# A change to a kernel

A Trainium2 kernel in raw Bass. Each change is traced through the code before it is run; then its result is given, and at the end why.

## The inputs

The reference program's inputs, by name, type and shape:

~~~text
L0_attn_x: float32 [8, 256, 128]
L0_attn_wq: float32 [1024, 128]
L0_attn_w_kv_down: float32 [64, 128]
L0_attn_w_k_up: float32 [1024, 64]
L0_attn_w_v_up: float32 [1024, 64]
L0_attn_wo: float32 [128, 1024]
L0_ffn_gate_w: float32 [128, 8]
L0_ffn_gate_b: float32 [8]
L0_ffn_w1: float32 [8, 128, 512]
L0_ffn_b1: float32 [8, 512]
L0_ffn_w2: float32 [8, 512, 128]
L0_ffn_b2: float32 [8, 128]
~~~

## The kernel

This version passes the check below. Parts that the changes do not touch are left out, as marked.

~~~python
from contextlib import ExitStack
import numpy as np
import concourse.bass as bass
from concourse import mybir
F32 = mybir.dt.float32
F32R = mybir.dt.float32r
BF16 = mybir.dt.bfloat16
I32 = mybir.dt.int32
U32 = mybir.dt.uint32
ALU = mybir.AluOpType
ACT = mybir.ActivationFunctionType
X_AXIS = mybir.AxisListType.X
P = 128
B, S, C = 8, 256, 128
NT = B * S // P
H, HD = 16, 64
HALF = HD // 2
LAT = 64
NG = 4
HPG = H // NG
NP = H // 2
NI = 2 * NG
E, FF = 8, 512
# ... lines 24 to 29 left out
SW = P + S
NQ = 4
TQ = NT // NQ
# ... lines 33 to 44 stand in the diff
FINAL_ORDER = tuple(FINALS.values()) + (7,)
Z_PART = 18
def host_constants():
    f = np.float32
    inv = (f(1.0) / f(10000.0) ** (np.arange(0, HD, 2, dtype=f) / f(HD))).astype(f)
    ang = np.arange(S, dtype=f)[None, :] * np.tile(inv, HPG)[:, None]
# ... lines 51 to 53 left out
    return {
        "c_rot": np.stack([np.concatenate([cos, -sin], 1), np.concatenate([sin, cos], 1)], 1).astype(f),
# ... lines 56 to 58 left out
        "c_expert": np.broadcast_to(e, (P, NT, E)).astype(f),
        "c_excl": np.broadcast_to((e[None, :] < e[:, None]).astype(f), (P, E, E)).copy(),
        "c_incl": np.broadcast_to((e[None, :] <= e[:, None]).astype(f), (P, E, E)).copy(),
        "c_tile": np.broadcast_to(np.arange(NR, dtype=f)[:, None], (P, NR, E)).copy(),
    }
def wait(eng, s, v):
    if not isinstance(v, int) or v > 0:
        eng.wait_ge(s, v)
def build(nc, x, wqT, w_dgT, w_kupT, w_vup, woT, gate_b, w1, b1, w2, b2,
          c_rot, c_ident, c_mask, c_before, c_expert, c_excl, c_incl, c_tile, out):
    with ExitStack() as ctx:
        def sb(name, shape, dt=F32):
            return ctx.enter_context(nc.sbuf_tensor(name, shape, dt))
        def sem(name):
            return ctx.enter_context(nc.semaphore(name))
        bank = [ctx.enter_context(nc.psum_tensor(f"bank{i}", [P, 512], F32)) for i in range(8)]
        s_bank, t_bank, j_bank, w_bank, o_bank, y_bank = bank[0:2], bank[2:4], bank[4], bank[5], bank[6], bank[7]
# ... lines 76 to 80 left out
        x_sb = sb("x_sb", [P, NT, C])
        xn = sb("xn", [P, NT, C])
# ... lines 83 to 85 left out
        rot = sb("rot", [P, 2, 2 * S])
# ... lines 87 to 93 left out
        ones16 = sb("ones16", [P, P], BF16)
# ... lines 95 to 99 left out
        rot_out = sb("rot_out", [P, 2, 2, 2 * S])
        staged = sb("staged", [P, 2, 2, 2, S])
        qk_sb = sb("qk_sb", [P, 2, NP, S])
# ... lines 103 to 109 left out
        ctxT = sb("ctxT", [P, NP, S])
        y_keep = sb("y_keep", [P, LEAD, 2 * C])
        gated = sb("gated", [P, 2 * C])
        res = sb("res", [P, 2, 2 * C])
        wdg = sb("wdg", [C, DW])
        wdg_h = sb("wdg_h", [C, DW], F32R)
        wdg_l = sb("wdg_l", [C, DW], F32R)
# ... lines 117 to 128 left out
        halfneg = sb("halfneg", [P, NT])
        st6 = sb("st6", [P, NT, 6])
# ... lines 131 to 136 stand in the diff
        topf = sb("topf", [P, NT, 2])
        estar = sb("estar", [P, NT])
# ... lines 139 to 150 left out
        wq_in = w1_sb[:, 0:H * HD]
        wkup = w1_sb[:, H * HD:2 * H * HD]
        xsT = sb("xsT", [P, 2, P])
        w1_own = sb("w1_own", [P, 2, FW])
        hidT = sb("hidT", [P, 2, FB, P])
        NC_IN = 5
# ... lines 157 to 164 stand in the diff
        rot_in = sem("rot_in")
        m_in = sem("m_in")
        f_in = sem("f_in")
        fb_in = sem("fb_in")
        zero_ready = sem("zero_ready")
        zero_out = sem("zero_out")
# ... lines 171 to 176 stand in the diff
        xT_low = sem("xT_low")
        wd_high = sem("wd_high")
        wd_low = sem("wd_low")
        wq_high = sem("wq_high")
        wq_low = sem("wq_low")
        wk_high = sem("wk_high")
        wk_low = sem("wk_low")
# ... lines 184 to 186 left out
        latT_done = sem("latT_done")
        latT_high = sem("latT_high")
        latT_low = sem("latT_low")
        lgT_ready = sem("lgT_ready")
# ... lines 191 to 193 left out
        hot_ready = sem("hot_ready")
# ... lines 195 to 198 left out
        scattered = sem("scattered")
        proj_done = sem("proj_done")
# ... lines 201 to 206 stand in the diff
        rden_ready = sem("rden_ready")
        probs_ready = [[sem(f"probs_ready{i}{k}") for k in range(2)] for i in range(2)]
# ... lines 209 to 226 left out
        g_in = [sem(f"g_in{b}") for b in range(B)]
        rows = (slice(0, P), slice(P, SW))
        w_part = [slice(i * S, (i + 1) * S) for i in range(W_PARTS)]
        def program(start, slot, finish, experts):
            start()
            for g in range(B * NP):
                if g == G_LEAD:
                    finish(LEAD - 1)
                    experts()
                slot(g)
# ... lines 237 to 243 stand in the diff
            if g and scaler(g - 1, i, k) != scaler(g, i, k):
                eng.wait_ge(probs_ready[i][k], g)
        def turned_to(u):
            t0, t1 = TURNS[u]
# ... lines 248 to 254 stand in the diff
            return slice(0, QW) if u > 1 else tokens(u)
        def over_tiles(eng, step):
# ... lines 257 to 259 left out
            with eng.Fori(1, NR // 2 - 1) as m:
# ... lines 261 to 265 left out
            return nc.values_load_multi_w_load_instructions(
                tile_e[0:1, bass.ds(first, count)], engines=[engine], min_val=0, max_val=E - 1)[1]
# ... lines 268 to 287 stand in the diff
                    n = slice(*TURNS[u])
                    sp.dma_start(x_sb[:, n, :], xv[:, n, :]).then_inc(x_in[u], 16)
# ... lines 290 to 310 stand in the diff
            def expert_weights(k):
                if k == 0:
                    sp.wait_ge(wq_low, W_PARTS)
                    sp.wait_ge(wk_low, W_PARTS)
                    w1_view = w1_sb[:].rearrange("p (e f) -> p e f", e=E)
                    sp.dma_start(w1_view[:, :, 0:FF], w1.rearrange("e c f -> c e f")).then_inc(f_in, 16)
                    sp.dma_start(w1_view[:, :, FF:FW], b1).then_inc(f_in, 16)
                elif k == 1:
                    for i in range(FB):
                        sp.dma_start(w2_sb[:, i], w2.rearrange("e (k p) c -> k p e c", p=P)[i]).then_inc(f_in, 16)
                else:
                    sp.dma_start(b2_all[:], b2.rearrange("e c -> (e c)").rearrange("(a n) -> a n", a=1)
                                 .broadcast_to([P, E * C])).then_inc(fb_in, 16)
                    sp.wait_ge(zero_ready, 1)
                    sp.dma_start(sorted_x.rearrange("(j p) c -> p j c", p=P),
                                 zeros.unsqueeze(1).broadcast_to([P, NR, C])).then_inc(zero_out, 16)
            def store(k):
                b = FINAL_ORDER[k]
                sp.wait_ge(res_ready, k + 1)
                sp.dma_start(out[b].rearrange("(n p) c -> p n c", p=P),
                             res[:, k % 2].rearrange("p (n c) -> p n c", c=C)).then_inc(out_done[k % 2], 16)
            def load(first, last):
                sp.dma_start(z[:, first:last, :],
                             sorted_x.rearrange("(j p) c -> p j c", p=P)[:, first:last, :]).then_inc(xs_in, 16)
            def slot(g):
                if g in FINALS:
                    store(FINAL_ORDER.index(FINALS[g]))
                if g == G_LEAD - 1:
                    sp.wait_ge(scattered, 16 * NT)
# ... lines 340 to 347 stand in the diff
                if b == B - 1:
                    store(B - 1)
            def experts():
                for q, n in enumerate((slice(0, Z_PART), slice(Z_PART, NR))):
                    sp.wait_ge(g_ready, q + 1)
                    sp.dma_start(sorted_g.rearrange("(j p) c -> p j c", p=P)[:, n, :], z[:, n, :]).then_inc(g_out, 16)
            program(start, slot, finish, experts)
            for i in range(2):
                sp.wait_ge(out_done[i], 16 * B // 2)
        @block.gpsimd
        def _(pool):
# ... lines 359 to 366 stand in the diff
                for i in range(2):
                    for k, c in enumerate(rows):
                        if scaler(g, i, k) == "pool":
                            take_turns(pool, g, i, k)
                            pool.wait_ge(rden_ready, g + 1)
                            wait(pool, probsT_done, 2 * g - 3 + i)
                            pool.tensor_scalar(probs[:, g % 2, i, c], pexp[:, g % 2, i, c], rden[:, g % 2, i, k:k + 1],
                                               1.0, ALU.mult, ALU.mult).then_inc(probs_ready[i][k], 1)
            def scatter(n):
# ... lines 376 to 378 left out
                pool.indirect_dma_start(
                    out=sorted_x, out_offset=bass.IndirectOffsetOnAxis(ap=pos[:, n:n + 1], axis=0),
                    in_=xn[:, n, :], in_offset=None).then_inc(scattered, 16)
# ... lines 382 to 385 left out
                    out=gate[:, n, :], out_offset=None, in_=sorted_g,
                    in_offset=bass.IndirectOffsetOnAxis(ap=pos[:, n:n + 1], axis=0)).then_inc(g_in[n // 2], 16)
# ... lines 388 to 394 stand in the diff
                pool.tensor_tensor(wk_l[:, c], wkup[:, c], wk_h[:, c].bitcast(F32), op=ALU.subtract).then_inc(wk_low, 1)
            def start():
                pool.memset(halfneg[:], -0.5)
                pool.memset(zeros, 0.0).then_inc(zero_ready, 1)
                pool.memset(mask[:, P:2 * P], 0.0).then_inc(zero_ready, 1)
                pool.wait_ge(zero_ready, 2)
                rstd(0)
# ... lines 402 to 425 stand in the diff
                def own_weights(t, i):
                    wait(pool, h_done, t - 1)
                    wait(pool, hid_ready, t - 1)
# ... lines 429 to 439 left out
                scale(G_LEAD + 1)
# ... lines 441 to 447 left out
        def _(dve):
            step = [0]
            def then(ins):
                step[0] += 1
                ins.then_inc(dve_step, 1)
# ... lines 453 to 459 stand in the diff
                dve.wait_ge(scores_done, g + 1)
                wait(dve, exp_done, 2 * g - 2)
                for i in range(2):
                    for k, c in enumerate(rows):
                        t = dve.tensor_tensor_reduce(masked[:, g % 2, i, c], s_bank[i][:, c], mask[:, c], -1.0, -NEG * 1e8,
                                                     ALU.add, ALU.min, negmax[:, g % 2, i, k:k + 1])
# ... lines 466 to 470 left out
            def scale(g):
                for i in range(2):
                    for k, c in enumerate(rows):
                        if scaler(g, i, k) == "vector":
                            take_turns(dve, g, i, k)
                            dve.wait_ge(rden_ready, g + 1)
                            wait(dve, probsT_done, 2 * g - 3 + i)
                            dve.tensor_scalar(probs[:, g % 2, i, c], pexp[:, g % 2, i, c], rden[:, g % 2, i, k:k + 1],
                                              None, ALU.mult).then_inc(probs_ready[i][k], 1)
            def stats(u, first=0, last=TQ):
                tiles = range(*TURNS[u])[first:last]
                dve.wait_ge(x_in[u], 16)
                for n in tiles:
                    m = dve.bn_stats(st6[:, n, :], x_sb[:, n, :])
                then(m)
                for n in tiles:
                    m = dve.bn_aggr(mv[:, n, :], st6[:, n, :])
# ... lines 488 to 493 stand in the diff
                for n in range(*TURNS[u]):
                    dve.tensor_scalar(xn[:, n, :], x_sb[:, n, :], mv[:, n, 0:1], rstd_all[:, n:n + 1],
                                      ALU.subtract, ALU.mult).then_inc(xn_ready, 1)
# ... lines 497 to 505 left out
            def logits(q):
                n = slice(q * TQ, (q + 1) * TQ)
                src = y_bank if q == 0 else w_bank
                dve.wait_ge(lat_copied, q + 1)
                if q == 0:
                    dve.wait_ge(gb_in, 16)
                dve.tensor_tensor(lg[:, n, :], src[:, TQ * LAT:TQ * DW].rearrange("p (n e) -> p n e", e=E),
                                  gb[:].unsqueeze(1).broadcast_to([P, TQ, E]), op=ALU.add).then_inc(lg_ready, 1)
            def best(q):
                dve.wait_ge(lg_ready, q + 1)
                for k in range(q * TQ, (q + 1) * TQ):
                    last = dve.max(top[:, k, :], lg[:, k, :])
                then(last)
            def best_at(q):
                for k in range(q * TQ, (q + 1) * TQ):
                    last = dve.max_index(topi[:, k, :], top[:, k, :], lg[:, k, :])
                then(last)
            def route_hot():
# ... lines 524 to 527 left out
                dve.tensor_copy(hot16[:], hot[:]).then_inc(hot_ready, 1)
# ... lines 529 to 541 left out
            def places():
                then(dve.tensor_tensor(rank[:], rank[:], hot[:], op=ALU.mult))
                then(dve.tensor_reduce(place_f[:], rank[:], X_AXIS, ALU.add))
                dve.tensor_copy(pos[:], place_f[:]).then_inc(pos_ready, 1)
            def tile_experts():
                then(dve.tensor_tensor(cmp[:], cum[0:1, 1, :].unsqueeze(1).broadcast_to([1, NR, E]), ctile[:], op=ALU.is_le))
                then(dve.tensor_reduce(tef[:], cmp[:], X_AXIS, ALU.add))
                dve.tensor_scalar(tile_e[:], tef[:], float(E - 1), None, ALU.min).then_inc(tile_ready, 1)
            def weight_low(s_high, v, lo, hi, whole, k, s_low):
                dve.wait_ge(s_high, v)
                dve.scalar_tensor_tensor(out=lo, in0=whole, scalar=k, in1=hi.bitcast(F32), op0=ALU.mult,
                                         op1=ALU.subtract).then_inc(s_low, 1)
            def query_low(i):
                c = w_part[i]
                weight_low(wq_high, i + 1, wq_l[:, c], wq_h[:, c], wq_in[:, c], HD ** -0.5, wq_low)
            def start():
                dve.memset(ones16[:], 1.0).then_inc(hot_ready, 1)
# ... lines 559 to 561 left out
                normalise(0)
                query_low(0)
# ... lines 564 to 590 stand in the diff
                dve.tensor_copy(y_keep[:, b, :], y_bank[:, 0:2 * C]).then_inc(y_read, 1)
            def finalise(b):
# ... lines 593 to 595 left out
                if b >= LEAD:
                    dve.wait_ge(y_step, NP * b + NP)
                    m = dve.tensor_tensor(gated[:], y_bank[:, 0:2 * C], g2, op=ALU.mult)
                    m.then_inc(y_read, 1)
                    dve.wait_ge(y_read, b + 1)
                else:
                    then(dve.tensor_tensor(gated[:], y_keep[:, b, :], g2, op=ALU.mult))
                wait(dve, out_done[k % 2], 16 * (k // 2))
                dve.tensor_tensor(res[:, k % 2], gated[:], x_sb[:, 2 * b:2 * b + 2, :].rearrange("p n c -> p (n c)"),
                                  op=ALU.add).then_inc(res_ready, 1)
            def slot(g):
                if g % NP == 2 and 0 < g // NP < LEAD:
# ... lines 608 to 656 stand in the diff
                    route_hot()
                if g == COUNT_SLOT + 1:
                    count_tiles()
                if g == COUNT_SLOT + 2:
                    first_tiles()
                if g == COUNT_SLOT + 3:
                    places()
                if g == COUNT_SLOT + 4:
# ... lines 665 to 672 stand in the diff
                else:
                    dve.wait_ge(tile_ready, 1)
            def experts():
                def turned_rows(t, i):
                    dve.wait_ge(xsT_done, t + 1)
                    wait(dve, h_done, t - 1)
                    dve.tensor_copy(xsT[:, i, :], bank[i][:, 0:P]).then_inc(xsT_ready, 1)
# ... lines 680 to 682 left out
                def step_of(t, i):
# ... lines 684 to 687 left out
                    if has(t, 0):
                        dve.wait_ge(e_done, t + 1)
                        dve.tensor_tensor(z[:, bass.ds(t, 1), :].rearrange("p a c -> p (a c)"), bank[6 + i][:, 0:C],
                                          b2_all[:, bass.ds(ids[i] * C, C)], op=ALU.add).then_inc(z_ready, 1)
                turned_rows(0, 0)
                denominators(G_LEAD + 1)
# ... lines 694 to 698 left out
        def _(act):
            def exponentials(g, i):
                act.wait_ge(masked_ready, 2 * g + i + 1)
                for k, c in enumerate(rows):
                    wait(act, probs_ready[i][k], g - 1)
                    e = act.activation(pexp[:, g % 2, i, c], masked[:, g % 2, i, c], ACT.Exp,
                                       bias=negmax[:, g % 2, i, k:k + 1], scale=-1.0,
                                       accum_out=rowsum[:, g % 2, i, k:k + 1])
                e.then_inc(exp_done, 1)
            def scale(g):
                for i in range(2):
                    for k, c in enumerate(rows):
                        if scaler(g, i, k) == "scalar":
                            take_turns(act, g, i, k)
                            act.wait_ge(rden_ready, g + 1)
                            wait(act, probsT_done, 2 * g - 3 + i)
                            act.mul(probs[:, g % 2, i, c], pexp[:, g % 2, i, c],
                                    rden[:, g % 2, i, k:k + 1]).then_inc(probs_ready[i][k], 1)
            def turned_probs(g):
                wait(act, pv_done, g - 1)
# ... lines 719 to 721 left out
            def ctx_out(g):
                act.wait_ge(pv_done, g + 1)
                wait(act, y_step, g + 1 - NP)
                act.copy(ctxT[:, g % NP, :], o_bank[:, 0:S]).then_inc(ctx_ready, 1)
            def turned(u):
                act.wait_ge(xT_done, u + 1)
                act.copy(xnT_h[:, tokens(u)], turned_to(u)).then_inc(xT_high, 1)
            def latents_high(u):
                act.wait_ge(latT_done, u + 1)
                act.copy(latT[0:LAT, tokens(u)], latents_to(u)[0:LAT, :]).then_inc(latT_high, 1)
            def logits_out(u):
                act.wait_ge(latT_done, u + 1)
                wait(act, lat_turned, u - 1)
                act.copy(lgT[LAT:DW, logits_at(u)], latents_to(u)[LAT:DW, :]).then_inc(lgT_ready, 1)
            def latents_copied(q):
                src = y_bank if q == 0 else w_bank
# ... lines 738 to 750 stand in the diff
                act.dma_start(ident[:], c_ident).then_inc(id_in, 16)
                act.dma_start(wkup[:, 0:S], w_kupT[:, 0:S]).then_inc(wk_in[0], 16)
                act.wait_ge(wd_in, 16)
# ... lines 754 to 789 stand in the diff
                more = g + 1 < B * NP and g != G_LEAD
                if more:
                    exponentials(g + 1, 0)
                if g > 1 and g not in (G_LEAD, G_LEAD + 1):
                    ctx_out(g - 2)
                if more:
                    exponentials(g + 1, 1)
                if g == B * NP - 1:
                    ctx_out(g - 1)
# ... lines 799 to 805 stand in the diff
                if g == G_LEAD:
                    ctx_out(g - 2)
                if g == G_LEAD:
                    exponentials(g + 1, 0)
                ctx_out(g - 1)
                if g == G_LEAD:
                    exponentials(g + 1, 1)
                    scale(g + 1)
            def experts():
                def step(t, i):
                    if has(t, 1):
                        act.wait_ge(h_done, t + 2)
                        wait(act, e_done, t)
                        o = 1 - i
                        for k in range(FB):
                            a = act.activation(hidT[:, o, k, :], bank[4 + o][:, k * P:(k + 1) * P], ACT.Gelu,
                                               bias=w1_own[:, o, FF + k:FF + k + 1])
                        a.then_inc(hid_ready, 1)
                over_tiles(act, step)
                for n in (slice(0, Z_PART), slice(Z_PART, NR)):
                    act.wait_ge(z_ready, n.stop)
                    act.activation(z[:, n, :], z[:, n, :], ACT.Silu, scale=float(TOP_K)).then_inc(g_ready, 1)
            program(start, slot, finish, experts)
        @block.tensor
        def _(pe):
            def split_matmul(o, lhs, rhs, start=True, stop=True):
                (lh, ll), (rh, rl) = lhs, rhs
                pe.matmul(o, lh, rh, start=start, stop=False)
# ... lines 834 to 841 stand in the diff
                    c = slice((2 * (n // 2) + half) * P, (2 * (n // 2) + half + 1) * P)
                    o, t = bank_of(m)[:, half * S:(half + 1) * S], slice(b * S, (b + 1) * S)
                    if n % 2 == 0:
                        last = split_matmul(o, (wq_h[:, c], wq_l[:, c]), (xnT_h[:, t], xnT_l[:, t]))
                    else:
                        pe.matmul(o, wk_h[:, c], latT[:, t], start=True, stop=False)
                        last = pe.matmul(o, wk_l[:, c], latT[:, t], start=False, stop=True)
# ... lines 849 to 856 stand in the diff
                for i, r in enumerate(half_rows):
                    m = pe.matmul(s_bank[i][:, 0:P], qk_sb[r, 0, p, 0:P], qk_sb[r, 1, p, 0:P], start=True, stop=True)
                m.then_inc(scores_done, 1)
            def turn(g):
                for i in range(2):
                    wait(pe, probsT_ready, 2 * g + i - 1)
# ... lines 863 to 867 left out
            def values(g):
                b = g // NP
                if g == G_LEAD:
                    pe.wait_ge(z_ready, NR)
                wait(pe, ctx_ready, g)
                pe.wait_ge(probsT_ready, 2 * g + 2)
                for i, r in enumerate(half_rows):
                    pe.matmul(o_bank[r, 0:S], lat_all[:, 2 * b, :], probsT[:, g % 2, i, 0:S], start=True, stop=False)
                for i, r in enumerate(half_rows):
                    m = pe.matmul(o_bank[r, P:S], lat_all[:, 2 * b + 1, :], probsT[:, g % 2, i, S:SW], start=False, stop=True)
                m.then_inc(pv_done, 1)
            def output(g):
                b, p = g // NP, g % NP
                if p == 0:
                    wait(pe, y_read, b)
# ... lines 883 to 889 left out
            def turn_rows(u):
                if u == 2:
                    pe.wait_ge(rope_done, NI)
                elif u > 2:
                    pe.wait_ge(lat_copied, u - 1)
                    pe.wait_ge(lg_ready, u - 1)
                for k, n in enumerate(range(*TURNS[u])):
                    pe.wait_ge(xn_ready, n + 1)
                    t = pe.transpose(turned_to(u)[:, k * P:(k + 1) * P], xn[:, n, :], ident[:])
                t.then_inc(xT_done, 1)
# ... lines 900 to 905 left out
            def turn_latents(q):
                pe.wait_ge(latT_low, q + 2)
                pe.wait_ge(lgT_ready, q + 2)
                if q == 0:
                    pe.wait_ge(eye_ready, 1)
                o = y_bank if q == 0 else w_bank
                for n in range(TQ):
                    k = (TQ * q + n) * P
                    pe.matmul(o[:, n * LAT:(n + 1) * LAT], latT[:, k:k + P], eye2[:], start=True, stop=True)
                for n in range(TQ):
                    m = pe.transpose(o[:, TQ * LAT + n * E:TQ * LAT + (n + 1) * E], lgT[LAT:DW, n * P:(n + 1) * P],
                                     ident[LAT:DW, LAT:DW])
                m.then_inc(lat_turned, 1)
            def count_tokens():
                pe.wait_ge(lat_copied, NQ)
                pe.wait_ge(lg_ready, NQ)
                pe.wait_ge(hot_ready, 3)
                pe.matmul(w_bank[:, 0:NT * E], cbef16[:], hot16[:].rearrange("p n e -> p (n e)"),
                          start=True, stop=False, skip_group_check=True)
                for n in range(NT - 1):
                    pe.matmul(w_bank[:, (n + 1) * E:NT * E].rearrange("p (n e) -> p n e", e=E), ones16[:],
                              hot16[:, n:n + 1, :].broadcast_to([P, NT - 1 - n, E]),
                              start=False, stop=(n == NT - 2), skip_group_check=True)
                for n in range(NT):
                    m = pe.matmul(w_bank[:, NT * E:(NT + 1) * E], ones16[:], hot16[:, n, :], start=False, stop=(n == NT - 1),
                                  skip_group_check=True)
                m.then_inc(cnt_done, 1)
            def value_output_weights(first, last):
                pe.wait_ge(w_in, 32)
                for h in range(first, last):
                    r = half_rows[h % 2]
                    m = pe.matmul(bank[2 + h // 8][r, (h // 2 % 4) * C:(h // 2 % 4 + 1) * C], wv_sb[r, h // 2, :],
# ... lines 938 to 987 stand in the diff
                if g > 1 and g not in (G_LEAD, G_LEAD + 1):
                    output(g - 2)
                if g > 0 and g != G_LEAD:
                    values(g - 1)
                if g >= B * NP - 2:
                    turn(g)
            def turn_tile(t, i):
                wait(pe, xsT_ready, t - 1)
                pe.transpose(bank[i][:, 0:P], z[:, t, :], ident[:]).then_inc(xsT_done, 1)
            def finish(b):
                g = NP * b + NP
                output(g - 2)
                values(g - 1)
                if g == G_LEAD:
                    pe.wait_ge(masked_ready, 2 * G_LEAD + 4)
                    pe.wait_ge(xs_in, 16)
                    turn_tile(0, 0)
                output(g - 1)
# ... lines 1006 to 1012 stand in the diff
                    if has(t, 1):
                        pe.wait_ge(xsT_ready, t + 2)
                        pe.wait_ge(w1_ready, t + 2)
                        wait(pe, hid_ready, t)
                        for k in range(FB):
                            m = pe.matmul(bank[4 + o][:, k * P:(k + 1) * P], w1_own[:, o, k * P:(k + 1) * P], xsT[:, o, :],
# ... lines 1019 to 1024 left out
                    if has(t, 0):
                        e = ids[i]
                        pe.wait_ge(hid_ready, t + 1)
                        if t == 1:
                            pe.wait_ge(xs_in, 32)
                            pe.wait_ge(y_read, LEAD)
                        wait(pe, z_ready, t - 1)
# ... lines 1032 to 1039 left out
def kernel(**inputs):
# ... lines 1041 to 1044 left out
    arrays = {
# ... lines 1046 to 1048 left out
        "w_kupT": np.tile(by_half(g["L0_attn_w_k_up"]), (2, 1)),
# ... lines 1050 to 1066 left out
~~~

## The check

Each version is built for the chip and then run in the instruction-level simulator with its race detector on. The run must end, and the outputs must be finite and agree with the reference within bounds. A version can fail by a data race, a semaphore race, a deadlock, NaN or inf, wrong values, a read of memory that it has not written, or a refusal by the build. The simulator fills memory that was never written with NaN and refuses most reads of bytes that still belong to an earlier tile.

## Change 1, to the kernel above

~~~diff
--- before.py
+++ after.py
@@ -33,12 +33,13 @@
 QW = TQ * P
 DW = LAT + E
 LEAD = 5
+AHEAD = 6
 G_LEAD = LEAD * NP
 TURNS = ((0, 2), (2, 4), (4, 8), (8, 12), (12, 16))
 W_PARTS = NG
-TWO_J = 20
-COUNT_SLOT = 18
-SCATTER_SLOT = 22
+TWO_J = 21
+COUNT_SLOT = 19
+SCATTER_SLOT = 23
 GATHER_SLOT = G_LEAD + 3
 GATHER_ORDER = (10, 11, 0, 1, 2, 3, 12, 13, 4, 5, 6, 7, 8, 9, 14, 15)
 FINALS = {48: 0, 50: 5, 52: 1, 54: 2, 56: 3, 58: 6, 60: 4}
@@ -131,6 +132,8 @@
         mv = sb("mv", [P, NT, 2])
         veps = sb("veps", [P, NT])
         rstd_all = sb("rstd_all", [P, NT])
+        negmean = sb("negmean", [P, NT])
+        shift_all = sb("shift_all", [P, NT])
         lg = sb("lg", [P, NT, E])
         top = sb("top", [P, NT, E])
         topi = sb("topi", [P, NT, E], U32)
@@ -157,8 +160,8 @@
         x_in = [sem(f"x_in{u}") for u in range(len(TURNS))]
         id_in = sem("id_in")
         c_in = sem("c_in")
-        wk_in = [sem(f"wk_in{i}") for i in range(2)]
-        wq_in_done = [sem(f"wq_in{i}") for i in range(2)]
+        wk_in = [sem(f"wk_in{i}") for i in range(3)]
+        wq_in_done = [sem(f"wq_in{i}") for i in range(3)]
         gb_in = sem("gb_in")
         wd_in = sem("wd_in")
         w_in = sem("w_in")
@@ -171,6 +174,7 @@
         dve_step = sem("dve_step")
         var_ready = sem("var_ready")
         rstd_ready = sem("rstd_ready")
+        pool_step = sem("pool_step")
         xn_ready = sem("xn_ready")
         xT_done = sem("xT_done")
         xT_high = sem("xT_high")
@@ -201,6 +205,7 @@
         rope_done = sem("rope_done")
         staged_ready = sem("staged_ready")
         qk_in = [sem(f"qk_in{i}") for i in range(NG)]
+        first_in = [sem(f"first_in{p}") for p in range(2)]
         scores_done = sem("scores_done")
         masked_ready = sem("masked_ready")
         exp_done = sem("exp_done")
@@ -237,7 +242,7 @@
             finish(B - 1)
         def scaler(g, i, k):
             busy = SCATTER_SLOT <= g - 1 < SCATTER_SLOT + NT or GATHER_SLOT <= g - 1 < GATHER_SLOT + NT
-            if g >= B * NP - 3:
+            if g == 0 or g >= B * NP - 3:
                 return ("vector", "pool")[i]
             return "pool" if k or not busy else ("vector", "scalar")[i]
         def take_turns(eng, g, i, k):
@@ -248,7 +253,7 @@
             return (bank[0], o_bank, w_bank, w_bank, w_bank)[u][:, 0:(t1 - t0) * P]
         def latents_to(u):
             t0, t1 = TURNS[u]
-            return (bank[1], bank[0], w_bank, w_bank, w_bank)[u][0:DW, 0:(t1 - t0) * P]
+            return (bank[1], y_bank, w_bank, w_bank, w_bank)[u][0:DW, 0:(t1 - t0) * P]
         def tokens(u):
             return slice(TURNS[u][0] * P, TURNS[u][1] * P)
         def logits_at(u):
@@ -268,20 +273,21 @@
         def has(t, lead):
             return not isinstance(t, int) or 0 <= t + lead < NR
         def bank_of(m):
-            return bank[4 + m % 2] if m < NI or m - NI >= TWO_J else j_bank
+            return bank[4 + m % 2] if m < NI or m - AHEAD >= TWO_J else j_bank
         half_rows = [slice(HD * i, HD * i + HD) for i in range(2)]
         block = ctx.enter_context(nc.Block())
-        def place_halves(eng, n, halves):
-            for half in halves:
-                for pair in range(2):
-                    eng.dma_start(qk_sb[half::2, :, 2 * (n % NG) + pair, :],
-                                  staged[HD * pair:HD * pair + HD, n % 2, half]).then_inc(qk_in[n % NG], 16)
+        def landed(n):
+            return 64 * (n // NG) + (64 if n % NG else 0)
         @block.sync
         def _(sp):
-            def place(n, halves=(0, 1)):
+            def place(n):
                 sp.wait_ge(staged_ready, 2 * n + 2)
                 wait(sp, scores_done, 2 * n + 2 - NP)
-                place_halves(sp, n, halves)
+                for pair in range(2):
+                    for half in range(2):
+                        sp.dma_start(qk_sb[half::2, :, 2 * (n % NG) + pair, :],
+                                     staged[HD * pair:HD * pair + HD, n % 2, half]).then_inc(
+                                         qk_in[n % NG] if n else first_in[pair], 16)
             def start():
                 xv = x.rearrange("b (n p) c -> p (b n) c", p=P)
                 def rows_in(u):
@@ -290,21 +296,23 @@
                 rows_in(0)
                 sp.dma_start(wq_in[:, 0:S], wqT[:, 0:S]).then_inc(wq_in_done[0], 16)
                 rows_in(1)
-                sp.dma_start(rot[:], c_rot).then_inc(rot_in, 16)
-                sp.dma_start(wq_in[:, S:], wqT[:, S:]).then_inc(wq_in_done[1], 16)
-                sp.dma_start(wkup[:, S:], w_kupT[:, S:]).then_inc(wk_in[1], 16)
+                for i in range(1, 3):
+                    c = slice(i * S, (i + 1) * S if i == 1 else H * HD)
+                    sp.dma_start(wq_in[:, c], wqT[:, c]).then_inc(wq_in_done[i], 16)
+                    sp.dma_start(wkup[:, c], w_kupT[:, c]).then_inc(wk_in[i], 16)
+                    if i == 1:
+                        sp.dma_start(rot[:], c_rot).then_inc(rot_in, 16)
                 sp.dma_start(mask[:, 0:P], c_mask).then_inc(m_in, 16)
                 sp.dma_start(mask[:, 2 * P:3 * P], c_mask).then_inc(m_in, 16)
                 sp.dma_start(wv_sb, w_vup).then_inc(w_in, 16)
                 sp.dma_start(wo_sb, woT).then_inc(w_in, 16)
                 sp.dma_start(gb[:], gate_b.rearrange("(a e) -> a e", a=1).broadcast_to([P, E])).then_inc(gb_in, 16)
                 rows_in(2)
-                place(0, (0,))
+                place(0)
                 place(1)
                 rows_in(3)
                 place(2)
                 rows_in(4)
-                place(3)
                 for dst, src in ((cex[:], c_expert), (cexcl[:], c_excl), (cincl[:], c_incl),
                                  (cbef, c_before), (ctile[:], c_tile[0:1])):
                     sp.dma_start(dst, src).then_inc(c_in, 16)
@@ -340,8 +348,8 @@
                     load(0, 4)
                     sp.wait_ge(xs_in, 16)
                     load(4, NR)
-                if g % 2 and g + NI < B * NP:
-                    place((g + NI) // 2)
+                if g % 2 and g + AHEAD < B * NP:
+                    place((g + AHEAD) // 2)
                 if g in (1, 3, 5):
                     expert_weights(g // 2)
             def finish(b):
@@ -359,8 +367,11 @@
             def rotated(m):
                 n = m // 2
                 pool.wait_ge(rope_done, m + 1)
-                if n >= 2:
-                    pool.wait_ge(qk_in[(n - 2) % NG], 64 * ((n - 2) // NG + 1))
+                if n == 2:
+                    pool.wait_ge(first_in[0], 32)
+                    pool.wait_ge(first_in[1], 32)
+                elif n > 2:
+                    pool.wait_ge(qk_in[(n - 2) % NG], landed(n - 2))
                 pool.tensor_tensor(staged[:, n % 2, :, m % 2, :], rot_out[:, m % 2, :, 0:S], rot_out[:, m % 2, :, S:2 * S],
                                    op=ALU.add).then_inc(staged_ready, 1)
             def scale(g):
@@ -388,7 +399,12 @@
             def rstd(u):
                 n = slice(*TURNS[u])
                 pool.wait_ge(var_ready, u + 1)
-                pool.tensor_tensor(rstd_all[:, n], veps[:, n], halfneg[:, n], op=ALU.pow).then_inc(rstd_ready, 1)
+                if u < 2:
+                    pool.tensor_tensor(rstd_all[:, n], veps[:, n], halfneg[:, n], op=ALU.pow).then_inc(rstd_ready, 1)
+                else:
+                    pool.tensor_tensor(rstd_all[:, n], veps[:, n], halfneg[:, n], op=ALU.pow).then_inc(pool_step, 1)
+                    pool.wait_ge(pool_step, u - 1)
+                    pool.tensor_tensor(shift_all[:, n], negmean[:, n], rstd_all[:, n], op=ALU.mult).then_inc(rstd_ready, 1)
             def key_low(i):
                 c = w_part[i]
                 pool.wait_ge(wk_high, i + 1)
@@ -402,24 +418,23 @@
                 key_low(0)
                 rstd(1)
                 key_low(1)
+                rotated(0)
                 key_low(2)
-                rotated(0)
-                rotated(1)
                 key_low(3)
-                for m in range(2, 7):
+                for m in range(2, AHEAD - 1):
                     rotated(m)
                 scale(0)
-                rotated(7)
+                rotated(AHEAD - 1)
             def slot(g):
                 if g + 1 < B * NP and g != G_LEAD:
                     scale(g + 1)
-                if g + NI < B * NP:
-                    rotated(g + NI)
+                if g + AHEAD < B * NP:
+                    rotated(g + AHEAD)
                 if SCATTER_SLOT <= g < SCATTER_SLOT + NT:
                     scatter(g - SCATTER_SLOT)
                 if GATHER_SLOT <= g < GATHER_SLOT + NT:
                     gather(GATHER_ORDER[g - GATHER_SLOT])
-                if g in (1, 5, 9):
+                if g in (2, 6, 10):
                     rstd(2 + g // 4)
             def experts():
                 ids = [None] * 2
@@ -453,7 +468,7 @@
                 dve.wait_ge(dve_step, step[0])
             def rotate(m):
                 dve.wait_ge(proj_done, m + 1)
-                wait(dve, staged_ready, m - 1)
+                wait(dve, staged_ready, max(m - 1, 2) if m > 1 else 0)
                 dve.tensor_tensor(rot_out[:, m % 2], bank_of(m)[:].unsqueeze(1).broadcast_to([P, 2, 2 * S]), rot[:],
                                   op=ALU.mult).then_inc(rope_done, 1)
             def row_max(g):
@@ -488,6 +503,8 @@
                 then(m)
             def variances(u):
                 n = slice(*TURNS[u])
+                if u > 1:
+                    dve.tensor_scalar(negmean[:, n], mv[:, n, 0], -1.0, None, ALU.mult)
                 dve.tensor_scalar(veps[:, n], mv[:, n, 1], LN_EPS, None, ALU.add).then_inc(var_ready, 1)
             def normalise(u):
                 dve.wait_ge(rstd_ready, u + 1)
@@ -564,27 +581,29 @@
                 stats(1)
                 variances(1)
                 turned_low(0)
+                query_low(1)
                 normalise(1)
                 latents_low(0)
                 dve.wait_ge(rot_in, 16)
                 rotate(0)
-                query_low(1)
+                rotate(1)
+                dve.wait_ge(rope_done, 2)
+                dve.tensor_tensor(staged[:, 0, :, 1, :], rot_out[:, 1, :, 0:S], rot_out[:, 1, :, S:2 * S],
+                                  op=ALU.add).then_inc(staged_ready, 1)
                 turned_low(1)
-                rotate(1)
-                query_low(2)
                 rotate(2)
                 latents_low(1)
+                query_low(2)
                 rotate(3)
-                query_low(3)
-                rotate(4)
-                rotate(5)
                 dve.wait_ge(m_in, 32)
                 dve.wait_ge(zero_ready, 2)
                 row_max(0)
-                rotate(6)
+                query_low(3)
+                rotate(4)
                 row_max(1)
                 denominators(0)
-                rotate(7)
+                scale(0)
+                rotate(5)
                 logits(0)
             def take_y(b):
                 dve.wait_ge(y_step, NP * b + NP)
@@ -608,49 +627,43 @@
                     take_y(g // NP - 1)
                 if g in FINALS and FINALS[g] >= LEAD:
                     finalise(FINALS[g])
-                if g in (4, 8, 12):
+                if g in (5, 9, 13):
                     turned_low(g // 4 + 1)
-                if g in (5, 9, 13):
+                if g in (6, 10, 14):
                     latents_low(g // 4 + 1)
-                if g in (7, 11, 15):
-                    logits(g // 4)
+                if g in (8, 12, 16):
+                    logits(g // 4 - 1)
                 if g + 2 < B * NP:
                     row_max(g + 2)
                 if g + 1 < B * NP and g != G_LEAD:
                     denominators(g + 1)
                     scale(g + 1)
-                if g == 0:
+                if g == 1:
                     stats(2, 0, 2)
-                if g == 1:
+                if g == 2:
                     stats(2, 2, 4)
                     variances(2)
-                if g == 2:
-                    normalise(2)
-                if g == 3:
+                if g == 4:
                     best(0)
                     best_at(0)
-                if g == 4:
+                if g == 5:
                     stats(3, 0, 2)
-                if g == 5:
+                if g == 6:
                     stats(3, 2, 4)
                     variances(3)
-                if g == 6:
-                    normalise(3)
-                if g == 7:
+                if g == 8:
                     best(1)
                     stats(4, 0, 2)
-                if g == 8:
+                if g == 9:
                     best_at(1)
-                if g == 9:
+                if g == 10:
                     stats(4, 2, 4)
                     variances(4)
-                if g == 10:
-                    normalise(4)
-                if g in (12, 15):
-                    best(g // 4 - 1 if g == 12 else 3)
                 if g in (13, 16):
-                    best_at(2 if g == 13 else 3)
-                if g == 14:
+                    best(g // 4 - 1)
+                if g in (14, 17):
+                    best_at(g // 4 - 1)
+                if g == 15:
                     dve.wait_ge(c_in, 16 * NC_IN)
                     dve.tensor_copy(cbef16[:], cbef).then_inc(hot_ready, 1)
                 if g == COUNT_SLOT - 1:
@@ -665,8 +678,8 @@
                     tile_experts()
                 if g in FINALS and FINALS[g] < LEAD:
                     finalise(FINALS[g])
-                if g + NI < B * NP:
-                    rotate(g + NI)
+                if g + AHEAD < B * NP:
+                    rotate(g + AHEAD)
             def finish(b):
                 if b == B - 1:
                     finalise(b)
@@ -738,13 +751,18 @@
                 act.wait_ge(lat_turned, q + 1)
                 act.copy(lat_all[:, q * TQ:(q + 1) * TQ, :].rearrange("p n l -> p (n l)"),
                          src[:, 0:TQ * LAT]).then_inc(lat_copied, 1)
+            def normalise(u):
+                act.wait_ge(rstd_ready, u + 1)
+                for n in range(*TURNS[u]):
+                    act.activation(xn[:, n, :], x_sb[:, n, :], ACT.Identity, bias=shift_all[:, n:n + 1],
+                                   scale=rstd_all[:, n:n + 1]).then_inc(xn_ready, 1)
             def query_high(i):
                 c = w_part[i]
-                act.wait_ge(wq_in_done[min(i, 1)], 16)
+                act.wait_ge(wq_in_done[min(i, 2)], 16)
                 act.mul(wq_h[:, c], wq_in[:, c], HD ** -0.5).then_inc(wq_high, 1)
             def key_high(i):
                 c = w_part[i]
-                act.wait_ge(wk_in[min(i, 1)], 16)
+                act.wait_ge(wk_in[min(i, 2)], 16)
                 act.copy(wk_h[:, c], wkup[:, c]).then_inc(wk_high, 1)
             def start():
                 act.dma_start(wdg[:], w_dgT).then_inc(wd_in, 16)
@@ -754,36 +772,34 @@
                 act.copy(wdg_h[:], wdg[:]).then_inc(wd_high, 1)
                 query_high(0)
                 key_high(0)
+                turned(0)
+                query_high(1)
+                key_high(1)
+                latents_high(0)
+                turned(1)
+                query_high(2)
+                key_high(2)
                 act.wait_ge(id_in, 16)
                 act.copy(eye2[0:LAT, :], ident[0:LAT, 0:LAT])
                 act.copy(eye2[LAT:P, :], ident[LAT:P, LAT:P]).then_inc(eye_ready, 1)
-                turned(0)
-                latents_high(0)
-                query_high(1)
-                turned(1)
-                key_high(1)
-                query_high(2)
-                key_high(2)
-                act.wait_ge(staged_ready, 2)
-                place_halves(act, 0, (1,))
+                logits_out(0)
                 latents_high(1)
+                logits_out(1)
                 query_high(3)
                 key_high(3)
-                logits_out(0)
-                logits_out(1)
-                latents_copied(0)
-                exponentials(0, 0)
-                exponentials(0, 1)
                 act.wait_ge(vo_done, 1)
                 for i in range(2):
                     act.copy(vo_sb[:, 4 * i:4 * i + 4, :].rearrange("p n c -> p (n c)"), bank[2 + i][:]).then_inc(vo_ready, 1)
+                exponentials(0, 0)
+                exponentials(0, 1)
+                latents_copied(0)
             def slot(g):
-                if g in (4, 8, 12):
+                if g in (5, 9, 13):
                     turned(g // 4 + 1)
-                if g in (5, 9, 13):
+                if g in (6, 10, 14):
                     latents_high(g // 4 + 1)
-                if g in (7, 11, 15):
-                    latents_copied(g // 4)
+                if g in (8, 12, 16):
+                    latents_copied(g // 4 - 1)
                 if g == COUNT_SLOT + 1:
                     act.wait_ge(cnt_done, 1)
                     act.copy(counts[:], w_bank[:, 0:(NT + 1) * E]).then_inc(cnt_read, 1)
@@ -799,7 +815,9 @@
                 turned_probs(g)
                 if more:
                     scale(g + 1)
-                if g in (5, 9, 13):
+                if g in (3, 7, 11):
+                    normalise(g // 4 + 2)
+                if g in (6, 10, 14):
                     logits_out(g // 4 + 1)
             def finish(b):
                 g = NP * b + NP
@@ -834,8 +852,8 @@
                 pe.matmul(o, lh, rl, start=False, stop=False)
                 return pe.matmul(o, ll, rh, start=False, stop=stop)
             def project(m):
-                b, n, g = m // NI, m % NI, m - NI
-                wait(pe, rope_done, m if 0 <= g <= TWO_J else m - 1)
+                b, n, g = m // NI, m % NI, m - AHEAD
+                wait(pe, rope_done, m if m >= NI and g <= TWO_J else m - 1)
                 if g == TWO_J + 1:
                     pe.wait_ge(cnt_read, 1)
                 for half in range(2):
@@ -849,8 +867,10 @@
                 last.then_inc(proj_done, 1)
             def scores(g):
                 p = g % NP
-                if p % 2 == 0:
-                    pe.wait_ge(qk_in[p // 2], 64 * (g // NP) + 64)
+                if g < 2:
+                    pe.wait_ge(first_in[g], 32)
+                elif p % 2 == 0:
+                    pe.wait_ge(qk_in[p // 2], landed(g // 2))
                 wait(pe, masked_ready, 2 * g)
                 for i, r in enumerate(half_rows):
                     pe.matmul(s_bank[i][:, P:SW], qk_sb[r, 0, p, P:S], qk_sb[r, 1, p, :], start=True, stop=True)
@@ -938,50 +958,53 @@
                                   wo_sb[r, h // 2, :], start=True, stop=True)
                 if last == H:
                     m.then_inc(vo_done, 1)
+            def keep_warm(n):
+                for _ in range(n):
+                    pe.matmul(y_bank[:], ones16[:], ones16[:].unsqueeze(1).broadcast_to([P, 4, P]), start=True, stop=True)
             def start():
+                pe.wait_ge(hot_ready, 1)
+                keep_warm(13)
                 pe.wait_ge(id_in, 16)
                 turn_rows(0)
+                keep_warm(4)
                 latents(0)
                 pe.wait_ge(wq_low, 1)
                 project(0)
-                turn_rows(1)
                 pe.wait_ge(wk_low, 1)
                 pe.wait_ge(latT_low, 1)
                 project(1)
+                turn_rows(1)
                 pe.wait_ge(wq_low, 2)
                 project(2)
+                value_output_weights(0, 8)
                 latents(1)
-                value_output_weights(0, 4)
                 pe.wait_ge(wk_low, 2)
                 project(3)
-                value_output_weights(4, 8)
+                value_output_weights(8, H)
+                pe.wait_ge(lgT_ready, 1)
+                scores(0)
+                turn_latents(0)
                 pe.wait_ge(wq_low, 3)
                 project(4)
-                turn_latents(0)
+                scores(1)
                 pe.wait_ge(wk_low, 3)
                 project(5)
-                scores(0)
-                pe.wait_ge(wq_low, 4)
-                project(6)
-                value_output_weights(8, 12)
-                scores(1)
-                pe.wait_ge(wk_low, 4)
-                project(7)
-                value_output_weights(12, H)
                 pe.wait_ge(vo_ready, 2)
                 pe.wait_ge(lat_copied, 1)
             def slot(g):
                 if g + 2 < B * NP:
                     scores(g + 2)
-                if g + NI < B * NP:
-                    project(g + NI)
+                if g < 2:
+                    wait(pe, wq_low if g == 0 else wk_low, 4)
+                if g + AHEAD < B * NP:
+                    project(g + AHEAD)
                 if g < B * NP - 2:
                     turn(g)
-                if g in (3, 7, 11):
-                    turn_rows(g // 4 + 2)
                 if g in (4, 8, 12):
+                    turn_rows(g // 4 + 1)
+                if g in (5, 9, 13):
                     latents(g // 4 + 1)
-                if g in (6, 10, 14):
+                if g in (7, 11, 15):
                     turn_latents(g // 4)
                 if g == COUNT_SLOT:
                     count_tokens()
@@ -1006,7 +1029,7 @@
             def experts():
                 pe.wait_ge(tile_ready, 1)
                 pe.wait_ge(f_in, 16 * (2 + FB))
-                pe.wait_ge(rope_done, NI * (LEAD + 1))
+                pe.wait_ge(rope_done, G_LEAD + AHEAD)
                 ids = [None] * 2
                 def step(t, i):
                     o = 1 - i
~~~

### Trace

1. Hunks in order.
   - Constants: `AHEAD = 6`; `TWO_J`, `COUNT_SLOT` and `SCATTER_SLOT` each +1.
   - Buffers `negmean`, `shift_all`; three semaphores each for `wk_in` and `wq_in_done`; new `pool_step`, `first_in[2]`.
   - `scaler(0)` splits vector/pool; `latents_to(1)` moves from `bank[0]` to `y_bank`; `bank_of` uses `AHEAD`; `landed` added.
   - SP: `place` alone does the four DMAs; `place(3)` moves to slot 1; weights come in three parts.
   - Pool: `rotated` waits change, `rstd(u>=2)` also makes `shift_all`, rotations run six ahead.
   - DVE: adds `negmean`, performs rotation sum 1, calls `scale(0)`; router steps move later.
   - ACT: `normalise` for u = 2..4; start reordered; `place_halves` removed.
   - PE: `keep_warm`, new waits in `project` and `scores`, start reordered.

2. Does sharing `staged_ready` between DVE and Pool race? Pool does `rotated(0)`, DVE adds rotation sum 1 into `staged[:, 0, :, 1, :]`. These are unordered, so a wait for 1 would be ambiguous. `rotate(2)` and `rotate(3)` wait `max(m - 1, 2)` = 2, `rotate(0)` and `rotate(1)` wait for nothing, and `place(0)` waits 2. Pool's `rotated(2)` needs `rope_done` 3, which follows the wait for 2. `rotate(4)` waits 3 and needs `rotated(2)`. The DVE sum reads `rot_out[:, 1]` after `dve.wait_ge(rope_done, 2)`, which covers the same-engine read after write. Every m is produced once: 0, (1 on DVE), 2..4, 5, then g+6 up to 63.

3. Arrival counts. n=0 increments `first_in[pair]` by 32 in total for each pair; `scores(0)` and `scores(1)` each wait for theirs. n=1: `landed(1)` = 64. n=4: `landed(4)` = 64 on `qk_in[0]`, correct because n=0 never touched it. n=5: 128 on `qk_in[1]`. Last: n=31 gives 64*7+64 = 512, eight places of 64. Pool reuse at m=4 waits both `first_in` at 32; m=6 waits `landed(1)`; m=12 waits `landed(4)` = 64. `place(8)`, the next user of `qk_in[0]`, needs `staged_ready` 18, beyond that Pool wait. SP slots give n=3 at g=1 up to 31 at g=57, none missing.

4. Does `place(4)` overwrite live `qk_sb`? It waits `scores_done` 2, head pairs 0 and 1 read. Closed.

5. Start on PE. `keep_warm` reads `ones16` after `hot_ready` 1, incremented by the memset; it writes `y_bank`, which nothing has yet filled with wanted data. Operands: bf16 128x128 stationary, 4x128 = 512 moving columns, one bank of output. The output is the flat `y_bank[:]` while the moving view is 3-D; element counts agree. The Trainium skill does not say whether a builder compares ranks, so a small doubt stays.

6. `latents(1)` then fills `y_bank[0:72, 0:256]`. Readers are `latents_high(1)`, `latents_low(1)` and `logits_out(1)`. The next writer, `turn_latents(0)`, waits `latT_low` 2 and `lgT_ready` 2. The ACT read of rows 64..71 and the DVE read of rows 0..63 lie in different quadrants, which the Trainium skill's PSUM page allows at one time. Next `output(0)` in slot 2 writes `y_bank`: `lat_copied` 1 was awaited, and `project(8)` before it waits `rope_done` 8, i.e. DVE `rotate(7)` in slot 1, after `logits(0)`. Ordered.

7. `scores(0)` overwrites banks 0 and 1. Bank 1 held `latents(0)`: `latT_low` 1 was waited for and the new `pe.wait_ge(lgT_ready, 1)` covers `logits_out(0)`. Bank 0 held turned rows; `latents(0)` consumes both of their copies, though its waits are left out.

8. Start progress. PE `project(2)` needs `rope_done` 1, `project(3)` 2, `project(4)` 3, `project(5)` 4. DVE `rotate(2)` needs `proj_done` 3 and Pool's `rotated(0)`, which follows only `key_low(1)`. ACT gives `key_high(1)` after `turned(0)`. `row_max(0)` needs `scores(0)`, which needs `place(0)`: reachable. `scores(1)` needs `masked_ready` 2, given before DVE's `query_low(3)`. `denominators(0)` needs the exponentials, reached after `vo_done`, whose matmuls precede `scores(0)`. Pool's `scale(0)` needs `rden_ready` 1, then `rotated(5)` follows DVE `rotate(5)`, which needs only `staged_ready` 4. No cycle.

9. Projection banks. m=6 and 7 use banks 4 and 5 in slots 0 and 1, with `rope_done` 5 and 6: prior users 4 and 5 are read. The slot waits for `wq_low` and `wk_low` 4 supply their last weights. m=8 takes `j_bank` with `rope_done` 8. `turn_rows(2)` on `w_bank` waits `rope_done` 8.

10. The switch back at `TWO_J = 21`: m - 6 >= 21 gives m=27, odd, so `bank[5]` = `w_bank` in slot 21. The `cnt_read` wait is at g == 22, m=28, on bank 4. In the old code m=28 took bank 4 and m=29, at g=21, took `w_bank` with the wait. So is `project(27)` unordered with ACT's `act.copy(counts[:], w_bank...)`?

11. `project(27)` has g=21 <= `TWO_J`, so it waits `rope_done` 27: `rotate(26)`, the tail of DVE slot 20. Before it in that slot DVE runs `denominators(21)`, consuming row sums of `exponentials(21)`, issued by ACT in slot 20 after the counts copy on a strict FIFO. `count_tiles()` also precedes `rotate(26)` in DVE slot 20, and must await the copied counts. Its wait is left out; its name and its place right after the copy make `cnt_read` the natural source. The explicit wait is misplaced by one slot, yet the `rope_done` chain very probably covers the access. m=28 on bank 4 waits `rope_done` 27, covering m=26 there.

12. Normalisation on ACT. `rstd(2)` waits `var_ready` 3 in Pool slot 2; `pool_step` values 1, 2, 3 match u-1. `negmean` precedes `veps`, whose increment comes last on the in-order DVE; `mv` was fenced by `then(m)`. ACT waits `rstd_ready` 3, then increments `xn_ready` 5..8 after DVE's first four. PE slot 4 uses them. Scatter's reads of `xn` follow through PE, `xT_done`, ACT, `xT_high`, DVE and `pos_ready`. `Identity` with per-partition scale and bias is x*rstd - mean*rstd, the same value with other rounding.

13. Router slots: turn 4, copy 5, latents 5, high/low 6, logits out at the end of 6, `turn_latents` 7, copied 8. `turn_rows(3)` in slot 8 waits `lat_copied` 2 and `lg_ready` 2, both from the head of slot 8. `best(3)` is at 16, `best_at(3)` at 17, hot at 18, count at 19. Scatter runs 23..38, before SP's wait in slot 39.

14. Probabilities: g=0, i=0 on DVE, then g=1 on Pool, guarded by `take_turns` at 1. Experts wait `rope_done` 46 = projections through slot 39.

15. No certain fault emerges. The riskiest access is `project(27)` into `w_bank`, closed by `rope_done` 27 behind `count_tiles` on DVE; next is the `keep_warm` shape. The forecast is a pass.

Verdict before the run: it passes the check (chance of passing: 80 in 100).

### Result

The version passed the check. It also gave the right result on a Trainium2 chip.

## Why change 1 passed

A near version failed with a data race:

~~~text
PsumBankConflict: PSUM bank conflict (core 0): PE WRITE(bank0) and the earlier Activation READ(bank0) both use PSUM bank 0, partitions 0-31, and nothing orders them: the earlier instruction is Activation instruction #16 and engine PE is only synchronized with Activation instructions through #11.
Prior Instruction I-2578 : ACT TensorCopy wait:S[latT_done]>=2 out=[dt.float32r@latT_set+256:[[2048, 64], [1, 256]]] in=[dt.float32@bank0_set:[[512, 64], [1, 256]]]  update:S[latT_high]++1
[cut]
~~~

From that version to this one:

~~~diff
--- before.py
+++ after.py
@@ -254,5 +254,5 @@
         def latents_to(u):
             t0, t1 = TURNS[u]
-            return (bank[1], bank[0], w_bank, w_bank, w_bank)[u][0:DW, 0:(t1 - t0) * P]
+            return (bank[1], y_bank, w_bank, w_bank, w_bank)[u][0:DW, 0:(t1 - t0) * P]
         def tokens(u):
             return slice(TURNS[u][0] * P, TURNS[u][1] * P)
@@ -783,6 +783,6 @@
                 act.copy(eye2[0:LAT, :], ident[0:LAT, 0:LAT])
                 act.copy(eye2[LAT:P, :], ident[LAT:P, LAT:P]).then_inc(eye_ready, 1)
+                logits_out(0)
                 latents_high(1)
-                logits_out(0)
                 logits_out(1)
                 query_high(3)
@@ -982,4 +982,5 @@
                 project(3)
                 value_output_weights(8, H)
+                pe.wait_ge(lgT_ready, 1)
                 scores(0)
                 turn_latents(0)
~~~

The weak place is `scores(0)`, now issued ahead of `turn_latents(0)`. In the earlier order `turn_latents(0)` ran first, and its waits for `latT_low` 2 and `lgT_ready` 2 also protected banks 0 and 1 from the score matmuls.

The near version kept `bank[0]` for `latents_to(1)`. Its message names the ACT read by `latents_high(1)`: it waits for `latT_done` 2, writes `latT` from column 256 and increments `latT_high`. The PE write to bank 0 is not printed in full; it is likely `scores(0)`. PE was synchronised with ACT only through #11, and the read was #16.

Now `latents_to(1)` is `y_bank`, so that read has left the score banks. `turn_latents(0)`, the next to put wanted data in `y_bank`, waits for both counts at 2. Bank 1 still holds `latents(0)`. `pe.wait_ge(latT_low, 1)` before `project(1)` guards its latent rows, and the new `pe.wait_ge(lgT_ready, 1)` guards the `logits_out(0)` read. The message does not test that second hazard. Placing `logits_out(0)` before `latents_high(1)` lets this wait finish without the second turn's read.

The deciding rule, from the message, is that a bank shared by two engines in one 32-partition quadrant needs an ordering. The Trainium skill's PSUM page says such an overlap is a hardware error.

The trace in hindsight. The forecast was right. Steps 6 and 7 decided it: they follow `latents(1)` into `y_bank` and close bank 1 with `lgT_ready` 1. No step that the verdict rests on is false, but step 8 is incomplete: besides `staged_ready` 4, `rotate(5)` waits for `proj_done` 6, which `project(5)` supplies.

Step 15 ranks `project(27)` as riskiest, while the near run shows the bank reuse at `scores(0)` was the real edge. Step 11 rests in part on the left-out wait in `count_tiles`. Recounted, `project(27)` runs at g = 21 and waits for `rope_done` 27, which `rotate(26)` supplies at the end of slot 20, after `count_tiles`. Step 7 rests on the left-out waits of `latents(0)`.

The pass settles the `keep_warm` shape doubt and, in the simulator, the `w_bank` doubt. The separate chip run gave the right result.

To carry over. When a matmul is moved ahead of another step on the tensor queue, list the waits of the step it overtakes and check, for each PSUM bank it writes, that every earlier reader is still covered.
